# Max pass one quad further ahead, shift tile at the end of its quad, and tail side work one quad earlier

A Trainium2 kernel in raw Bass, reviewed for correctness before it was run.

## The reference

~~~python
import numpy as np
import jax
import jax.numpy as jnp
def _softmax(x, axis=-1):
    return jax.nn.softmax(x, axis=axis)
def _gelu(x):
    return jax.nn.gelu(x, approximate=True)
def _silu(x):
    return jax.nn.silu(x)
def _sigmoid(x):
    return jax.nn.sigmoid(x)
def _layernorm(x, axis=-1, eps=1e-05):
    m = jnp.mean(x, axis=axis, keepdims=True)
    v = jnp.var(x, axis=axis, keepdims=True)
    return (x - m) / jnp.sqrt(v + eps)
def _scatter_add(tgt, idx, src, axis=0):
    return tgt.at[idx].add(src)
def _segment_sum(src, seg, n):
    return jax.ops.segment_sum(src, seg, n)
kernel_name = 'mk_hybrid_d1_jaxref_r8_5dcdee'
def setup_inputs(seed: int=0):
    np.random.seed(seed)
    _w = jnp.asarray
    def _L0_attn_a_setup():
        import jax, jax.numpy as jnp
        import numpy as np
        DIM = 128
        H = 16
        HD = DIM // H // 2
        LAMBDA_INIT = 0.8 - 0.6 * float(np.exp(-0.3 * 0))
        EPS = 1e-05
        def _rms_norm(x, w, eps):
            return x * jax.lax.rsqrt(jnp.mean(jnp.square(x), axis=-1, keepdims=True) + eps) * w
        key = jax.random.key(seed)
        ks = jax.random.split(key, 9)
        B, N = (4, 512)
        return {'x': jax.random.normal(ks[0], (B, N, DIM), jnp.float32), 'w_qkv': jax.random.normal(ks[1], (3 * DIM, DIM), jnp.float32) * 0.02, 'w_proj': jax.random.normal(ks[2], (DIM, DIM), jnp.float32) * 0.02, 'b_proj': jnp.zeros((DIM,), jnp.float32), 'lambda_q1': jax.random.normal(ks[3], (HD,), jnp.float32) * 0.1, 'lambda_k1': jax.random.normal(ks[4], (HD,), jnp.float32) * 0.1, 'lambda_q2': jax.random.normal(ks[5], (HD,), jnp.float32) * 0.1, 'lambda_k2': jax.random.normal(ks[6], (HD,), jnp.float32) * 0.1, 'sub_norm_w': jnp.ones((2 * HD,), jnp.float32)}
    _L0_attn_a_in = _L0_attn_a_setup()
    def _L0_attn_b_setup():
        import jax, jax.numpy as jnp
        import numpy as np
        HID = 128
        HEADS = 16
        HEAD_DIM = HID // HEADS
        key = jax.random.key(seed)
        ks = jax.random.split(key, 6)
        N, S = (4, 512)
        scale = 1.0 / np.sqrt(HID)
        return {'x': jax.random.normal(ks[0], (N, S, HID), dtype=jnp.float32), 'Wq': jax.random.normal(ks[1], (HID, HID), dtype=jnp.float32) * scale, 'Wk': jax.random.normal(ks[2], (HID, HID), dtype=jnp.float32) * scale, 'Wv': jax.random.normal(ks[3], (HID, HID), dtype=jnp.float32) * scale, 'Wo': jax.random.normal(ks[4], (HID, HID), dtype=jnp.float32) * scale, 'bo': jnp.zeros((HID,), dtype=jnp.float32)}
    _L0_attn_b_in = _L0_attn_b_setup()
    def _L0_ffn_setup():
        import jax, jax.numpy as jnp
        import numpy as np
        TOP_K = 8
        key = jax.random.key(seed)
        ks = jax.random.split(key, 6)
        B, S, D, F, E = (2, 128, 128, 64, 64)
        x = jax.random.normal(ks[0], (B, S, D), dtype=jnp.float32)
        centroids = jax.random.normal(ks[1], (E, D), dtype=jnp.float32) * 0.05
        expert_biases = jnp.zeros((E,), dtype=jnp.float32)
        Ws_up = jax.random.normal(ks[2], (D, F), dtype=jnp.float32) / np.sqrt(D)
        Ws_down = jax.random.normal(ks[3], (F, D), dtype=jnp.float32) / np.sqrt(F)
        W_up = jax.random.normal(ks[4], (E, D, F), dtype=jnp.float32) / np.sqrt(D)
        W_down = jax.random.normal(ks[5], (E, F, D), dtype=jnp.float32) / np.sqrt(F)
        return {'x': x, 'centroids': centroids, 'expert_biases': expert_biases, 'Ws_up': Ws_up, 'Ws_down': Ws_down, 'W_up': W_up, 'W_down': W_down}
    _L0_ffn_in = _L0_ffn_setup()
    _d = {'L0_attn_a_x': _L0_attn_a_in['x'], 'L0_attn_a_w_qkv': _L0_attn_a_in['w_qkv'], 'L0_attn_a_w_proj': _L0_attn_a_in['w_proj'], 'L0_attn_a_b_proj': _L0_attn_a_in['b_proj'], 'L0_attn_a_lambda_q1': _L0_attn_a_in['lambda_q1'], 'L0_attn_a_lambda_k1': _L0_attn_a_in['lambda_k1'], 'L0_attn_a_lambda_q2': _L0_attn_a_in['lambda_q2'], 'L0_attn_a_lambda_k2': _L0_attn_a_in['lambda_k2'], 'L0_attn_a_sub_norm_w': _L0_attn_a_in['sub_norm_w'], 'L0_attn_b_Wq': _L0_attn_b_in['Wq'], 'L0_attn_b_Wk': _L0_attn_b_in['Wk'], 'L0_attn_b_Wv': _L0_attn_b_in['Wv'], 'L0_attn_b_Wo': _L0_attn_b_in['Wo'], 'L0_attn_b_bo': _L0_attn_b_in['bo'], 'L0_ffn_centroids': _L0_ffn_in['centroids'], 'L0_ffn_expert_biases': _L0_ffn_in['expert_biases'], 'L0_ffn_Ws_up': _L0_ffn_in['Ws_up'], 'L0_ffn_Ws_down': _L0_ffn_in['Ws_down'], 'L0_ffn_W_up': _L0_ffn_in['W_up'], 'L0_ffn_W_down': _L0_ffn_in['W_down']}
    _x0 = _d['L0_attn_a_x']
    _d['L0_attn_a_x'] = jax.random.normal(jax.random.fold_in(jax.random.key(seed), 1), (2, 1024, 128), dtype=_x0.dtype)
    del _x0
    return _d
def reference(L0_attn_a_x, L0_attn_a_w_qkv, L0_attn_a_w_proj, L0_attn_a_b_proj, L0_attn_a_lambda_q1, L0_attn_a_lambda_k1, L0_attn_a_lambda_q2, L0_attn_a_lambda_k2, L0_attn_a_sub_norm_w, L0_attn_b_Wq, L0_attn_b_Wk, L0_attn_b_Wv, L0_attn_b_Wo, L0_attn_b_bo, L0_ffn_centroids, L0_ffn_expert_biases, L0_ffn_Ws_up, L0_ffn_Ws_down, L0_ffn_W_up, L0_ffn_W_down):
    def _L0_attn_a_ref(x, w_qkv, w_proj, b_proj, lambda_q1, lambda_k1, lambda_q2, lambda_k2, sub_norm_w):
        import jax, jax.numpy as jnp
        import numpy as np
        DIM = 128
        H = 16
        HD = DIM // H // 2
        LAMBDA_INIT = 0.8 - 0.6 * float(np.exp(-0.3 * 0))
        EPS = 1e-05
        def _rms_norm(x, w, eps):
            return x * jax.lax.rsqrt(jnp.mean(jnp.square(x), axis=-1, keepdims=True) + eps) * w
        B, N, C = x.shape
        scale = HD ** (-0.5)
        qkv = x @ w_qkv.T
        q, k, v = jnp.split(qkv, 3, axis=-1)
        q = q.reshape(B, N, H, 2, HD)
        k = k.reshape(B, N, H, 2, HD)
        v = v.reshape(B, N, H, 2 * HD)
        lam = jnp.exp(jnp.sum(lambda_q1 * lambda_k1)) - jnp.exp(jnp.sum(lambda_q2 * lambda_k2)) + LAMBDA_INIT
        def sdpa(qi, ki):
            s = jnp.einsum('bnhd,bmhd->bhnm', qi, ki) * scale
            p = jax.nn.softmax(s, axis=-1)
            return jnp.einsum('bhnm,bmhe->bhne', p, v)
        a1 = sdpa(q[:, :, :, 0], k[:, :, :, 0])
        a2 = sdpa(q[:, :, :, 1], k[:, :, :, 1])
        o = a1 - lam * a2
        o = _rms_norm(o, sub_norm_w, EPS) * (1.0 - LAMBDA_INIT)
        o = o.transpose(0, 2, 1, 3).reshape(B, N, C)
        return o @ w_proj.T + b_proj
    def _L0_attn_b_ref(x, Wq, Wk, Wv, Wo, bo):
        import jax, jax.numpy as jnp
        import numpy as np
        HID = 128
        HEADS = 16
        HEAD_DIM = HID // HEADS
        N, S, _ = x.shape
        q = (x @ Wq).reshape(N, S, HEADS, HEAD_DIM)
        k = (x @ Wk).reshape(N, S, HEADS, HEAD_DIM)
        v = (x @ Wv).reshape(N, S, HEADS, HEAD_DIM)
        q = jnp.swapaxes(q, 1, 2)
        k = jnp.swapaxes(k, 1, 2)
        v = jnp.swapaxes(v, 1, 2)
        energy = jnp.einsum('nahd,nbhd->nab', q, k)
        attention = jax.nn.softmax(energy / np.sqrt(HEAD_DIM), axis=2)
        out = jnp.einsum('nab,nbsd->nasd', attention, v)
        out = out.reshape(N, S, HID)
        return out @ Wo + bo
    def _L0_ffn_ref(x, centroids, expert_biases, Ws_up, Ws_down, W_up, W_down):
        import jax, jax.numpy as jnp
        import numpy as np
        TOP_K = 8
        B, S, D = x.shape
        E = centroids.shape[0]
        T = B * S
        xf = x.reshape(T, D)
        shared = jax.nn.silu(xf @ Ws_up) @ Ws_down
        aff = xf @ centroids.T
        biased = aff + expert_biases
        _, idx = jax.lax.top_k(biased, TOP_K)
        sel = jnp.take_along_axis(aff, idx, axis=1)
        w = jax.nn.sigmoid(sel)
        w = w / (jnp.sum(w, axis=-1, keepdims=True) + 1e-08)
        cw = jnp.zeros((T, E), dtype=x.dtype).at[jnp.arange(T)[:, None], idx].add(w)
        h = jax.nn.silu(jnp.einsum('td,edf->etf', xf, W_up))
        y = jnp.einsum('etf,efd->etd', h, W_down)
        routed = jnp.einsum('etd,te->td', y, cw)
        return (shared + routed).reshape(B, S, D)
    x = L0_attn_a_x
    x = x + _L0_attn_a_ref(_layernorm(x, axis=-1), L0_attn_a_w_qkv, L0_attn_a_w_proj, L0_attn_a_b_proj, L0_attn_a_lambda_q1, L0_attn_a_lambda_k1, L0_attn_a_lambda_q2, L0_attn_a_lambda_k2, L0_attn_a_sub_norm_w)
    x = x + _L0_ffn_ref(_layernorm(x, axis=-1), L0_ffn_centroids, L0_ffn_expert_biases, L0_ffn_Ws_up, L0_ffn_Ws_down, L0_ffn_W_up, L0_ffn_W_down)
    x = x + _L0_attn_b_ref(_layernorm(x, axis=-1), L0_attn_b_Wq, L0_attn_b_Wk, L0_attn_b_Wv, L0_attn_b_Wo, L0_attn_b_bo)
    x = x + _L0_ffn_ref(_layernorm(x, axis=-1), L0_ffn_centroids, L0_ffn_expert_biases, L0_ffn_Ws_up, L0_ffn_Ws_down, L0_ffn_W_up, L0_ffn_W_down)
    return x
_drawn_inputs = setup_inputs
def setup_inputs(seed=0):
    import zlib
    import numpy as np
    out = dict(_drawn_inputs(seed))
    spreads = {'L0_attn_a_b_proj': (0.0, 0.1),
     'L0_attn_a_sub_norm_w': (1.0, 0.2),
     'L0_attn_b_bo': (0.0, 0.1),
     'L0_ffn_expert_biases': (0.0, 0.1)}
    factors = {'L0_attn_a_lambda_q1': 8.0,
     'L0_attn_a_lambda_k1': 8.0,
     'L0_attn_a_lambda_q2': 8.0,
     'L0_attn_a_lambda_k2': 8.0}
    for name, (base, spread) in spreads.items():
        noise = np.random.default_rng([zlib.crc32(name.encode()), seed]).standard_normal(out[name].shape)
        drawn = base * np.exp(spread * noise) if base else spread * noise
        out[name] = jnp.asarray(drawn.astype(out[name].dtype))
    for name, factor in factors.items():
        out[name] = (out[name] * factor).astype(out[name].dtype)
    return out
~~~

## The kernel before

This version passed the check below.

Parts that the change does not touch are left out, as marked.

~~~python
from contextlib import ExitStack
import numpy as np
import concourse.bass as bass
from concourse import mybir
F32 = mybir.dt.float32
F32R = mybir.dt.float32r
BF16 = mybir.dt.bfloat16
ALU = mybir.AluOpType
ACT = mybir.ActivationFunctionType
AX_X = mybir.AxisListType.X
P = 128
BATCH, SEQ, DIM = 2, 1024, 128
NT = BATCH * SEQ // P
TB = SEQ // P
TOK = BATCH * SEQ
BANK = 512
NCH = TOK // BANK
SHIFTS = 4 * BANK // P
LN_EPS = 1e-5
HEADS_A = 16
HD_A = DIM // HEADS_A // 2
SUBS = 2 * HEADS_A
R = 4
GPB = SUBS // R
NG = BATCH * GPB
VD = 2 * HD_A
SCALE_A = HD_A ** -0.5
LAMBDA_INIT = 0.8 - 0.6 * float(np.exp(-0.3 * 0))
EPS_A = 1e-5
Q_SLOTS = (0, 0, 0, 1, 2, 1)
K_SLOTS = (2, 1, 0, 0, 0, 1)
STRIP = 32
SLOTS = STRIP // HD_A
SHIFT_SLOT = SLOTS - 1
STACK_WRITES = 16 * 2 * 4
FIRST_LOADS = 16 * 2 * len(Q_SLOTS)
MAX_LOADS = 16 * 2 * R
QPG = 2 * TB
NQ = NG * QPG
LEAD = 11
BODY = 2 * QPG
HEAD_Q = 4
PRING = 4
SCORE_ORDER = (1, 3, 0, 2)
def max_tile(a):
    half, j = a // (2 * TB), a // 2 % TB
    return 2 * (j // 4) + a % 2, 4 * half + j % 4
HEADS_B = 16
HD_B = DIM // HEADS_B
SCALE_B = float(1.0 / np.sqrt(HD_B))
S0 = HEADS_B
S1 = SEQ // S0
E, F, TOPK = 64, 64, 8
PAIRS = E // 2
FULL = PAIRS // 2
WIDES = FULL + 1
LAG = 4
FPLACES = 4
HPLACES = LAG + 1
ZSLOTS = 3
GSLOTS = 3
def max_pass_items():
    index = {}
    for g in range(-LEAD, NQ):
        for key in quad_items(g):
            index[key] = len(index)
    return index
def quad_items(g):
    return [("max", g + LEAD, j) for j in range(2)] if 0 <= g + LEAD < NQ else []
def shift_at(g):
    return (g + 2) // TB if (g + 2) % TB == 0 and 0 <= (g + 2) // TB < 2 * NG else None
ITEM = max_pass_items()
def output_at(g):
    return (g - 10) // TB if g >= 10 and (g - 10) % TB == 0 and (g - 10) // TB < 2 * NG else None
def score_tiles():
    tiles = {}
    for g in range(-LEAD, NQ + 4):
        for p in range(R):
            if 0 <= g < NQ:
                tiles["score", g, p] = len(tiles)
            if p == 1 and output_at(g) is not None:
                tiles["out", output_at(g)] = len(tiles)
            if p == 1 and shift_at(g) is not None:
                tiles["shift", shift_at(g)] = len(tiles)
    return tiles
TILE = score_tiles()
TILE_NAME = list(TILE)
def exps(s, p):
    return R * s + p + 1
DVE_OUT = 2 * NG - 2
def ring_order(names):
    return {n: i for i, n in enumerate(names)}
A_ITEM = ring_order(["wT"] + [("xT", c) for c in range(NCH)] + [("va", c) for c in range(NCH)] + ["centT"])
A_LATE = A_ITEM["va", 0]
def a_bank(n):
    return n % 4 if n < A_LATE else 4 + (n - A_LATE) % 3
UP_PIECES = 8
UP_PARTS = 2 * UP_PIECES
def up_piece(s):
    k = (s - 28) // QPG
    return k if s >= 28 and (s - 28) % QPG == 0 and k < UP_PIECES else None
D_ITEM = ring_order([("qk", j, c) for c in range(NCH) for j in range(2)])
SIDE = {
    NQ - 11: [("heads_T", 0)], NQ - 10: [("proj", 0), ("stats", ("f", 0))], NQ - 9: [("norm", ("f", 0))],
    NQ - 7: [("x_T", ("f", 0))], NQ - 6: [("affinity", 0)], NQ - 5: [("top", 0)], NQ - 4: [("sum", 0)], NQ - 2: [("gate_T", 0)],
    (0, 2): [("heads_T", 1)], (0, 4): [("proj", 1), ("stats", ("f", 1))], (0, 6): [("norm", ("f", 1))],
    (0, 8): [("x_T", ("f", 1))], (0, 9): [("affinity", 1)], (0, 11): [("top", 1)], (0, 13): [("sum", 1)],
    (0, 14): [("heads", 1)], (0, 15): [("gate_T", 1)],
    (1, 2): [("heads_T", 2)], (1, 4): [("proj", 2), ("stats", ("f", 2))], (1, 5): [("y_T", 0), ("stats", ("b", 0))],
    (1, 6): [("norm", ("f", 2))], (1, 7): [("norm", ("b", 0))], (1, 8): [("x_T", ("f", 2))], (1, 9): [("affinity", 2)],
    (1, 10): [("heads_T", 3)], (1, 11): [("x_T", ("b", 0)), ("top", 2)], (1, 12): [("proj", 3), ("stats", ("f", 3))],
    (1, 13): [("sum", 2)], (1, 14): [("norm", ("f", 3))], (1, 15): [("gate_T", 2)],
    (2, 1): [("x_T", ("f", 3))], (2, 4): [("affinity", 3)], (2, 6): [("top", 3)], (2, 7): [("sum", 3)], (2, 8): [("gate_T", 3)],
    (4, 1): [("sum", 5)], (4, 3): [("gate_T", 5)],
    (6, 1): [("sum", 7)], (6, 3): [("gate_T", 7)], (6, 7): [("y_T", 5)],
    (7, 5): [("y_T", 6)],
    (8, 0): [("y_T", 7)],
}
def also(where, *items):
    SIDE[where] = SIDE.get(where, []) + list(items)
for n, b in ((2, 0), (4, 1)):
    c, f = 2 * b + 1, 2 * b + NCH
    also((n, 5), ("y_T", n - 1), ("stats", ("b", c)))
    also((n, 7), ("norm", ("b", c)))
    also((n, 9), ("x_T", ("b", c)))
    also((n, 10), ("gram", b))
    also((n, 11), ("gram_k", b))
# ... lines 128 to 134 left out
    also((n + 1, 3), ("mix_back", b))
    also((n + 1, 5), ("out_b", 2 * b), ("stats", ("f", f)))
    also((n + 1, 6), ("out_b", 2 * b + 1), ("stats", ("f", f + 1)))
    also((n + 1, 7), ("y_T", n), ("norm", ("f", f)))
    also((n + 1, 8), ("norm", ("f", f + 1)))
    also((n + 1, 9), ("x_T", ("f", f)))
    if b == 0:
        also((n + 1, 9), ("stats", ("b", 2)))
    also((n + 1, 10), ("affinity", f))
    also((n + 1, 11), ("x_T", ("f", f + 1)))
    if b == 0:
        also((n + 1, 11), ("norm", ("b", 2)))
    also((n + 1, 12), ("top", f))
    if b == 0:
        also((n + 1, 13), ("x_T", ("b", 2)))
    also((n + 1, 13), ("sum", f))
    also((n + 1, 14), ("affinity", f + 1))
    also((n + 1, 15), ("gate_T", f))
    also((n + 1, 16), ("top", f + 1))
def full_before(g):
    n, w = divmod(g, WIDES)
# ... lines 156 to 158 left out
DVE_SIDE = ("proj", "stats", "norm", "y_T", "out_b", "top", "sum")
POOL_SIDE = ("stats", "x_T", "affinity", "top", "sum", "heads")
POOL_BUSY = 6
def works(where, stages):
    return any(st[0] in stages for st in SIDE.get(where, ()))
def low_on_pool(g):
    here = divmod(g + 1, WIDES)
    if not POOL_BUSY <= g < 2 * NCH * WIDES - 5:
        return False
    if works(here, POOL_SIDE) or works(here, ("norm",)) or works(divmod(g + 2, WIDES), ("norm",)):
        return False
    return (works(here, DVE_SIDE) or here[1] % 3 == 0)
def lows_before(g, pool):
    return sum(low_on_pool(k) == pool for k in range(g))
SIDE_STEPS = sorted([k for k in SIDE if isinstance(k, int)]) + sorted([k for k in SIDE if not isinstance(k, int)])
BY_DVE = ("proj", "y_T", "out_b", "gram", "gram_k", "q_k", "energy", "mix_T", "v_mix")
BY_ACT = ("heads_T", "x_T", "affinity", "gate_T", "v_all")
SIDE_ITEMS = [(st, not isinstance(k, int)) for k in SIDE_STEPS for st in SIDE[k] if st[0] in BY_DVE + BY_ACT]
SIDE_ITEM = ring_order([st for st, _ in SIDE_ITEMS])
TAIL_SIDE = [st for st, late in SIDE_ITEMS if not late]
TAIL_ITEMS = sum(not late for _, late in SIDE_ITEMS)
FREED_DVE = ring_order([st for st, late in SIDE_ITEMS if st[0] in BY_DVE or not late])
FREED_ACT = ring_order([st for st, late in SIDE_ITEMS if st[0] in BY_ACT and late])
SIDE_ORDER = [st for st, _ in SIDE_ITEMS]
LN = ring_order([("a", c) for c in range(NCH)] + [st[1] for k in SIDE_STEPS for st in SIDE[k] if st[0] == "stats"])
TAIL_BANK, DOWN_BANK, SIDE_BANK = 1, 6, 7
def score_banks():
    wide, bank = TILE["score", NQ - LEAD + 1, 0], []
    for n in range(len(TILE)):
        bank.append(4 + n % 3 if n < wide else 3 if n == wide else bank[n - 4])
    bank[TILE["out", 2 * NG - 1]] = DOWN_BANK
    before = [max((m for m in range(max(0, n - 8), n) if bank[m] == bank[n]), default=None) for n in range(len(TILE))]
    return bank, before
SCORE_BANK, TILE_BEFORE = score_banks()
def side_bank(item):
    return TAIL_BANK if SIDE_ITEM[item] < TAIL_ITEMS else SIDE_BANK
def bank_before(item):
    n = SIDE_ITEM[item]
    return SIDE_ORDER[n - 1] if n else None
def chunk_of(key):
    return key[1] % NCH
def hybrid_layer(nc, x, w_qkv, w_proj, b_proj, lam_q1, lam_k1, lam_q2, lam_k2, sub_w,
                 w_q, w_k, w_v, w_o, b_o, cent, e_bias, ws_up, ws_down, w_up, w_down, out):
    ctx = ExitStack()
    with ctx:
        used = {}
        def sb(name, shape, dt=F32, where=ctx):
            used[where] = used.get(where, 0) + int(np.prod(shape[1:])) * (2 if dt == BF16 else 4)
            return where.enter_context(nc.sbuf_tensor(name, shape, dt))
        def sem(name):
            return ctx.enter_context(nc.semaphore(name))
        X = sb("X", [P, NT, DIM])
        XC = sb("XC", [P, NT, DIM])
        SQ = sb("SQ", [P, NT, DIM])
        XT = sb("XT", [P, TOK])
        raw = ExitStack()
        RAWU = sb("RAWU", [P, E * F], where=raw); RAWD = sb("RAWD", [P, PAIRS * DIM], where=raw)
        RAWSU = sb("RAWSU", [P, P], where=raw); RAWSD = sb("RAWSD", [P, DIM], where=raw)
        raw.close()
        WUL = sb("WUL", [P, E * F], F32R); WDL = sb("WDL", [P, PAIRS * DIM], F32R)
        WSUL = sb("WSUL", [P, P], F32R); WSDL = sb("WSDL", [P, DIM], F32R)
        WUH = sb("WUH", [P, E * F], F32R); WDH = sb("WDH", [P, PAIRS * DIM], F32R)
        WSUH = sb("WSUH", [P, P], F32R); WSDH = sb("WSDH", [P, DIM], F32R)
        ident = sb("ident", [P, P]); identb = sb("identb", [P, P], BF16)
        WT = sb("WT", [P, 4, DIM])
        CT = sb("CT", [P, E]); WVT = sb("WVT", [P, DIM])
        T8 = sb("T8", [P, HD_B]); H16 = sb("H16", [P, HEADS_B])
        BLK = sb("BLK", [P, DIM])
        WB = sb("WB", [P, 4, DIM])
        BPROJ = sb("BPROJ", [P, DIM]); BO = sb("BO", [P, DIM]); EBIAS = sb("EBIAS", [P, E])
        SUBW = sb("SUBW", [P, 2, VD])
        LAM = sb("LAM", [P, 4, HD_A]); lam_p = sb("lam_p", [P, 2, HD_A]); lam_s = sb("lam_s", [P, 2])
# ... lines 231 to 233 left out
        POWER = sb("POWER", [P, 1]); MINUS = sb("MINUS", [P, 1])
        top8 = sb("top8", [P, 4, TOPK]); wsum = sb("wsum", [P, 4]); wrec = sb("wrec", [P, 4])
        lam_e = sb("lam_e", [P, 2]); neg_lam = sb("neg_lam", [P, 1])
        VALL = XC[:].rearrange("p t c -> p (t c)").rearrange("p (g t v) -> p g t v", g=NG, t=TB)
        O = XT[:].rearrange("p (g t v) -> p g t v", g=NG, t=TB)
        kept = used[ctx]
        prep = ExitStack()
        PARTS = sb("PARTS", [P, 3, 2, TOK], BF16, where=prep)
        R1 = SQ[:].rearrange("p t c -> p (t c)").rearrange("p (j n) -> p j n", j=4)
        WQKV = sb("WQKV", [P, 3, DIM], where=prep); WPRJ = sb("WPRJ", [P, DIM], where=prep); CENT = sb("CENT", [E, DIM], where=prep)
        ZEROS = sb("ZEROS", [P, SEQ], BF16, where=prep); ONES = sb("ONES", [P, SEQ], BF16, where=prep)
        prep.close()
        attn = ExitStack()
        PR = sb("PR", [P, PRING, R, BANK], where=attn)
        KB = sb("KB", [P, 2, SEQ], BF16, where=attn)
        QB = sb("QB", [P, 2, SEQ], BF16, where=attn)
        VG = sb("VG", [P, 2, TB, 2, STRIP], where=attn)
        OTS = sb("OTS", [P, 2, BANK], where=attn)
        SHP = sb("SHP", [P, 2, R, 4, SHIFTS // R], BF16, where=attn)
        SHT = sb("SHT", [4 * SHIFTS, 2, P], BF16, where=attn)
        ZERO = sb("ZERO", [P, SHIFTS], where=attn)
        QA = sb("QA", [P, 2, R // 2, SEQ], BF16, where=attn)
        KA = sb("KA", [P, 2, R // 2, BANK], BF16, where=attn)
        NEGMAX = sb("NEGMAX", [P, 2, SHIFTS], where=attn); SHR = sb("SHR", [P, SHIFTS], where=attn)
        OSB = sb("OSB", [P, 2, 4 * R, VD + 1], where=attn)
        ORC = sb("ORC", [P, 4 * R], where=attn); ORT = sb("ORT", [P, 4 * R], where=attn); TM = sb("TM", [P, 4 * R, VD], where=attn)
        attn.close()
        HF = sb("HF", [P, FPLACES, 2, BANK])
        HH = sb("HH", [P, HPLACES, 2, BANK], F32R); HL = sb("HL", [P, HPLACES, 2, BANK], F32R)
        YS = sb("YS", [P, BANK])
        GRAM = sb("GRAM", [P, DIM]); GK = sb("GK", [P, DIM])
        QK = sb("QK", [P, DIM]); QKR = sb("QKR", [P, HEADS_B])
        EN = sb("EN", [P, HEADS_B]); en_m = sb("en_m", [P, 1]); en_s = sb("en_s", [P, 1]); en_r = sb("en_r", [P, 1])
        MIXT = sb("MIXT", [P, DIM]); MIX = sb("MIX", [P, DIM]); VMIX = sb("VMIX", [P, DIM])
        VP = sb("VP", [P, S0, S1]); RT = sb("RT", [P, SEQ])
# ... lines 269 to 271 left out
        XH = sb("XH", [P, TOK], F32R); XL = sb("XL", [P, TOK], F32R)
        CWT = sb("CWT", [E, BANK]); GATE = sb("GATE", [P, GSLOTS, 2, BANK])
        assert used[ctx] <= 207 * 1024, used[ctx]
        CH = SQ[:, TB:TB + 4, 0:E]
        AFF, BI, EX, BR = (SQ[:, j:j + 2, :].rearrange("p t c -> p (t c)").rearrange("p (t e) -> p t e", e=E)
                           for j in (TB + 4, TB + 6, 0, 2))
        PS = ctx.enter_context(nc.psum_tensor("PS", [P, 8, BANK], F32))
        q_stack = nc.dram_tensor("q_stack", (NG, R, HD_A, SLOTS, SEQ), BF16, kind="Internal").ap()
        k_stack = nc.dram_tensor("k_stack", (NG, R, HD_A, SLOTS, SEQ), BF16, kind="Internal").ap()
        gate_d = nc.dram_tensor("gate_d", (2 * NCH, E, BANK), F32, kind="Internal").ap()
        mixed_d = nc.dram_tensor("mixed_d", (BATCH, S0, HD_B, HEADS_B, S1), F32, kind="Internal").ap()
# ... lines 283 to 324 left out
        def _(sp):
# ... lines 326 to 335 left out
            def fill_shift_rows(b):
                for stack, fill in ((q_stack, ZEROS), (k_stack, ONES)):
                    rows = stack[b * GPB:(b + 1) * GPB].rearrange("g r d c n -> (g r d) c n")[:, len(Q_SLOTS):SLOTS, :]
                    sp.dma_start(rows, fill[:].unsqueeze(1).to_broadcast([P, SLOTS - len(Q_SLOTS), SEQ])).then_inc(st_w[b], 16)
            def write_parts(b, part):
                for j, (stack, slots) in enumerate(((q_stack, Q_SLOTS), (k_stack, K_SLOTS))):
# ... lines 342 to 344 left out
                    rows = stack[b * GPB:(b + 1) * GPB].rearrange("g r d c n -> (g r d) c n")[:, places[0]:places[-1] + 1:step, :]
                    sp.dma_start(rows, src.unsqueeze(1).to_broadcast([P, len(places), SEQ])).then_inc(st_w[b], 16)
            def first_rows(part):
                for tile, j, slots in ((QB, 0, Q_SLOTS), (KB, 1, K_SLOTS)):
# ... lines 349 to 421 left out
            def write_gates(n):
                sp.wait_ge(*evacuated(("gate_T", n)))
                sp.dma_start(gate_d[n], CWT[:]).then_inc(gate_w, 16)
            write_gates(0)
# ... lines 426 to 442 left out
        def _(pool):
# ... lines 444 to 492 left out
            def shift_parts(hs):
                pool.wait_ge(m_free, ITEM["max", TB * hs + TB - 1, 1] + 1)
                u = hs % 2
                top, rest = (t.rearrange("p (r t) -> p r t", r=R) for t in (NEGMAX[:, u, :], SHR[:]))
                nc.gpsimd.tensor_tensor(SHP[:, u, :, 0, :], top, ZERO[:].rearrange("p (r t) -> p r t", r=R), op=ALU.add).then_inc(sh_split, 1)
                pool.wait_ge(sh_split, (4 * hs + 1))
                nc.gpsimd.tensor_tensor(rest, top, SHP[:, u, :, 0, :], op=ALU.subtract).then_inc(sh_split, 1)
                pool.wait_ge(sh_split, (4 * hs + 2))
                nc.gpsimd.tensor_tensor(SHP[:, u, :, 1, :], rest, ZERO[:].rearrange("p (r t) -> p r t", r=R), op=ALU.add).then_inc(sh_split, 1)
# ... lines 502 to 513 left out
            nc.gpsimd.tensor_tensor(lam_s[:], lam_p[:, :, 0], lam_p[:, :, 1], op=ALU.add).then_inc(lam_in, 1)
            link(nc.gpsimd.tensor_scalar(SUBW[:], SUBW[:], 1.0 - LAMBDA_INIT, None, ALU.mult))
            shift_parts(0)
            values(0, 0)
# ... lines 518 to 521 left out
            link(nc.gpsimd.tensor_tensor(neg_lam[:], lam_e[:, 1:2], lam_e[:, 0:1], op=ALU.subtract))
            link(nc.gpsimd.tensor_scalar(neg_lam[:], neg_lam[:], -LAMBDA_INIT, None, ALU.add))
            def output(k):
                pool.wait_ge(out_ok, k + 1)
# ... lines 526 to 534 left out
                pool.wait_ge(o_step, base + 4)
                link(nc.gpsimd.tensor_scalar(each[:, :, 1], each[:, :, 1], neg_lam[:], None, ALU.mult))
                nc.gpsimd.tensor_tensor(TM[:], OSB[:, k % 2, :, 0:VD], ORC[:].unsqueeze(2).to_broadcast([P, 4 * R, VD]),
                                        op=ALU.mult).then_inc(o_step, 1)
# ... lines 539 to 556 left out
            def heads(b):
                pool.wait_ge(v_cp, NG)
                nc.gpsimd.tensor_tensor(
                    XC[:, b * TB:(b + 1) * TB, :].rearrange("p t (g v) -> p t g v", v=2 * VD),
                    O[:, b * GPB:(b + 1) * GPB, :, :].rearrange("p g t v -> p t g v"),
                    SUBW[:].rearrange("p j v -> p (j v)").unsqueeze(1).unsqueeze(1).to_broadcast([P, TB, GPB, 2 * VD]),
                    op=ALU.mult).then_inc(heads_ok, 1)
            for hs in range(1, 2 * NG):
                shift_parts(hs)
                if hs >= 2:
                    output(hs - 2)
                if hs % 2 == 0 and hs < 2 * NG - 2:
                    pool.wait_ge(av_done, TB * hs)
                    values((hs // 2 + 1) % 2, hs // 2 + 1)
                if 2 <= hs < 2 * NG - 1:
                    heads_norm(hs - 2)
                if hs == 3:
                    pool.wait_ge(ln_xn, NCH)
                    nc.gpsimd.tensor_tensor(X[:], X[:], BPROJ[:].unsqueeze(1).to_broadcast([P, NT, DIM]), op=ALU.add).then_inc(xb_ok, 1)
                if hs >= 6 and hs % 2 == 0 and hs // 2 - 3 < UP_PIECES:
                    low_up(hs // 2 - 3)
                if hs == 2 * NG - 3:
                    heads(0)
            def side(where):
                for stage, arg in SIDE.get(where, ()):
                    if stage == "heads":
                        heads(arg)
                    elif stage == "x_T" and arg[0] == "f":
                        cols = slice(chunk_of(arg) * BANK, (chunk_of(arg) + 1) * BANK)
                        pool.wait_ge(xh_ok, arg[1] + 1)
                        nc.gpsimd.tensor_tensor(XL[:, cols], XT[:, cols], XH[:, cols].bitcast(F32), op=ALU.subtract).then_inc(xl_ok, 1)
                    elif stage == "stats":
                        root_of(arg)
                    elif stage == "affinity":
                        pool.wait_ge(*evacuated(("affinity", arg)))
                        nc.gpsimd.tensor_tensor(BI, AFF, EBIAS[:].unsqueeze(1).to_broadcast([P, 4, E]), op=ALU.add).then_inc(bi_ok, 1)
                    elif stage == "top":
                        pool.wait_ge(top_ok, arg + 1)
                        pool.wait_ge(ex_ok, arg + 1)
                        nc.gpsimd.tensor_tensor(EX, EX, BR, op=ALU.mult).then_inc(picked, 1)
                    elif stage == "sum":
                        pool.wait_ge(wrec_ok, arg + 1)
                        if arg:
                            pool.wait_ge(*evacuated(("gate_T", arg - 1)))
                        nc.gpsimd.tensor_tensor(CH, EX, wrec[:].unsqueeze(2).to_broadcast([P, 4, E]), op=ALU.mult).then_inc(ch_ok, 1)
                    elif stage == "x_T":
                        tiles = X[:, 4 * arg[1]:4 * arg[1] + 4, :]
                        pool.wait_ge(ln_xn, LN[arg] + 1)
                        nc.gpsimd.tensor_tensor(tiles, tiles, BO[:].unsqueeze(1).to_broadcast([P, 4, DIM]), op=ALU.add).then_inc(x_biased, 1)
            def low(g):
                pool.wait_ge(hh_ok, g + 1)
                if g >= HPLACES:
                    pool.wait_ge(down_ok, g - HPLACES + 1)
                k, f, u = g % HPLACES, g % FPLACES, 2 if is_full(g) else 1
                nc.gpsimd.tensor_tensor(HL[:, k, 0:u, :], HF[:, f, 0:u, :], HH[:, k, 0:u, :].bitcast(F32),
                                        op=ALU.subtract).then_inc(hl_pool, 1)
            for where in range(NQ - BODY + HEAD_Q, NQ):
                side(where)
                if where == NQ - 10:
                    heads_norm(2 * NG - 3)
            for k in (2 * NG - 2, 2 * NG - 1):
                output(k)
                heads_norm(k)
            for g in range(2 * NCH * WIDES):
                n, w = divmod(g, WIDES)
                side((n, w))
                if g and low_on_pool(g - 1):
                    low(g - 1)
            if low_on_pool(2 * NCH * WIDES - 1):
                low(2 * NCH * WIDES - 1)
        @block.scalar
        def _(act):
            def evac(key, dst, src):
                n = A_ITEM[key]
                act.wait_ge(a_full, n + 1)
                nc.scalar.activation(dst, src(a_bank(n)), ACT.Copy).then_inc(a_free, 1)
            def transposed(c):
                evac(("xT", c), XT[:, c * BANK:(c + 1) * BANK], lambda n: PS[:, n, :])
            def values(c):
                b, h = c // 2, c % 2
# ... lines 637 to 686 left out
            def exp_quad(s):
                if s >= PRING:
                    act.wait_ge(av_done, s - (PRING - 1))
                for p, r in enumerate(SCORE_ORDER):
# ... lines 691 to 693 left out
                    if p == 0 and s >= 9 and (s - 9) % TB == 0 and (s - 9) // TB < DVE_OUT:
                        evac_out((s - 9) // TB)
                    if p == 1 and output_at(s) is not None and output_at(s) < DVE_OUT:
                        copy_out(output_at(s))
                if up_piece(s) is not None:
                    high_up(up_piece(s))
            def evac_out(k):
# ... lines 701 to 714 left out
            def side(where, routing=False):
                for item in SIDE.get(where, ()):
                    stage, arg = item
                    bank = side_bank(item) if item in SIDE_ITEM else None
                    if routing and (stage != "affinity" or item in TAIL_SIDE):
                        continue
                    if item in TAIL_SIDE:
                        if stage == "affinity":
                            act.wait_ge(*evacuated(item))
                            nc.scalar.activation(EX, AFF, ACT.Exp, scale=-1.0).then_inc(ex_ok, 1)
                    elif stage == "heads_T":
                        side_evac(item, XT[:, arg * BANK:(arg + 1) * BANK], PS[:, bank, :])
                    elif stage == "x_T":
                        cols = slice(chunk_of(arg) * BANK, (chunk_of(arg) + 1) * BANK)
                        act.wait_ge(side_full, SIDE_ITEM[item] + 1)
                        if arg[0] == "b" or arg[1] >= NCH:
                            act.wait_ge(xl_ok, arg[1] % NCH + 1)
                        if arg[0] == "b":
                            nc.scalar.activation(XT[:, cols], PS[:, bank, :], ACT.Copy).then_inc(side_act, 1)
                        else:
                            nc.scalar.activation(XT[:, cols], PS[:, bank, :], ACT.Copy)
                            nc.scalar.activation(XH[:, cols], PS[:, bank, :], ACT.Copy).then_inc(xh_ok, 1)
                            act.wait_ge(xh_ok, arg[1] + 1)
                            act.sem_inc(side_act, 1)
                    elif stage == "affinity":
                        if not routing:
                            side_evac(item, AFF, PS[:, bank, 0:4 * E].rearrange("p (t e) -> p t e", e=E))
                            continue
                        act.wait_ge(*evacuated(item))
                        act.wait_ge(ch_ok, arg)
                        nc.scalar.activation(EX, AFF, ACT.Sigmoid).then_inc(ex_ok, 1)
                    elif stage == "gate_T":
                        act.wait_ge(gate_w, 16 * arg)
                        side_evac(item, CWT[:], PS[0:E, bank, :])
# ... lines 749 to 765 left out
            def high(g):
                if g >= HPLACES:
                    act.wait_ge(down_ok, g - HPLACES + 1)
                if is_full(g):
                    act.wait_ge(hf_ok, full_before(g) + 1)
                else:
                    act.wait_ge(silu_ok, g + 1)
                k, f, u = g % HPLACES, g % FPLACES, 2 if is_full(g) else 1
# ... lines 774 to 807 left out
        def _(dve):
            nsteps = [0]
            def link(ins):
                nsteps[0] += 1
                ins.then_inc(dve_step, 1)
                dve.wait_ge(dve_step, nsteps[0])
            def stats(key):
                n, c = LN[key], chunk_of(key)
                for t in range(4):
# ... lines 817 to 820 left out
                link(last)
                nc.vector.tensor_scalar(ln_ve[:, n % 2, :], ln_mv[:, n % 2, :, 1], LN_EPS, None, ALU.add).then_inc(ln_var, 1)
            def norm(key):
                n, c = LN[key], chunk_of(key)
                dve.wait_ge(ln_r_ok, n + 1)
# ... lines 826 to 920 left out
            def side(where):
                for item in SIDE.get(where, ()):
# ... lines 923 to 938 left out
                    elif stage in ("proj", "out_b"):
# ... lines 940 to 942 left out
                        else:
                            dve.wait_ge(x_biased, arg + 1)
                        nc.vector.tensor_tensor(tiles, tiles, PS[:, bank, :], op=ALU.add).then_inc(side_dve, 1)
                    elif stage == "y_T":
                        tiles = X[:, 4 * (arg % NCH):4 * (arg % NCH) + 4, :].rearrange("p t c -> p (t c)")
                        nc.vector.tensor_tensor(tiles, tiles, PS[:, bank, :], op=ALU.add).then_inc(side_dve, 1)
                    elif stage == "stats":
                        c = chunk_of(arg)
# ... lines 951 to 982 left out
                    elif stage == "energy":
                        link(nc.vector.tensor_reduce(en_m[:], PS[:, bank, 0:HEADS_B], axis=AX_X, op=ALU.max))
                        nc.vector.tensor_scalar(EN[:], PS[:, bank, 0:HEADS_B], en_m[:], None, ALU.subtract).then_inc(side_dve, 1)
                        dve.wait_ge(*evacuated(item))
                        dve.sem_inc(en_in, 1)
# ... lines 988 to 1020 left out
        def _(pe):
            mm = nc.tensor.matmul
            def ring(key, items, full, free, put):
                n = items[key]
                if n >= 4:
                    pe.wait_ge(free, n - 3)
                put(a_bank(n) if items is A_ITEM else 4 + n % 4).then_inc(full, 1)
            def transposes(tiles):
                def put(n):
                    for j, t in enumerate(tiles):
# ... lines 1031 to 1090 left out
            def m_items(which):
                for key in which:
# ... lines 1093 to 1115 left out
                    last.then_inc(m_full, 1)
            def shift_tile(hs):
                n = TILE["shift", hs]
                bank_free(n)
                pe.wait_ge(sh_split, 4 * (hs + 1))
# ... lines 1121 to 1123 left out
            def bank_free(n):
                before = TILE_BEFORE[n]
                if before is not None:
                    kind, *at = TILE_NAME[before]
                    if kind == "score":
                        pe.wait_ge(p_ready, exps(*at))
                    elif kind == "out":
                        pe.wait_ge(out_ok, at[0] + 1)
                    else:
                        pe.wait_ge(sht_ok, at[0] + 1)
                elif SCORE_BANK[n] == 3:
                    pe.wait_ge(m_free, ITEM["max", NQ - 1, 1] + 1)
            def scores(s, p):
                n, q = TILE["score", s, p], s % QPG
# ... lines 1138 to 1156 left out
            def weighted_values(s, h):
# ... lines 1158 to 1164 left out
                    pe.wait_ge(v_cp, s // QPG + 1)
                if mt == 0 and s:
                    pe.wait_ge(o_evac, s // TB)
                cols = slice(h * BANK // 2, (h + 1) * BANK // 2) if mt else slice(0, BANK)
                for r in range(R):
                    last = mm(PS[STRIP * r:STRIP * (r + 1), 7, cols], VG[:, u, mt, r // 2, :], PR[:, s % PRING, r, cols],
                              start=mt == 0, stop=mt == TB - 1 and h == 1)
                if h:
                    last.then_inc(av_done, 1)
            def quad(s):
                items = quad_items(s)
                scored, valued = s >= 0, s >= 1
                if scored:
                    scores(s, 0)
                m_items(items[:1])
                if scored:
                    scores(s, 1)
                if output_at(s) is not None:
                    out_tile(output_at(s))
                if valued:
                    weighted_values(s - 1, 0)
                if shift_at(s) is not None:
                    shift_tile(shift_at(s))
                if scored:
                    scores(s, 2)
                m_items(items[1:2])
                if scored:
                    scores(s, 3)
                if s >= NQ - BODY + HEAD_Q:
                    side(s)
                if valued:
                    weighted_values(s - 1, 1)
            def side(where):
                for item in SIDE.get(where, ()):
                    stage, arg = item
                    bank = side_bank(item) if item in SIDE_ITEM else None
                    if item not in SIDE_ITEM:
                        continue
                    before = bank_before(item)
                    if before is not None:
                        pe.wait_ge(*evacuated(before))
                    elif SIDE_ITEM[item] == 0:
                        pe.wait_ge(m_free, ITEM["max", NQ - 1, 1] + 1)
                    if stage == "heads_T":
                        pe.wait_ge(heads_ok, arg // 2 + 1)
                        last = transposes([XC[:, 4 * arg + j, :] for j in range(4)])(bank)
                    elif stage == "proj":
                        pe.wait_ge(*evacuated(("heads_T", arg)))
                        last = tokens(XT, WT[:, 3, :], arg)(bank)
                    elif stage == "x_T":
                        c = chunk_of(arg)
                        pe.wait_ge(ln_xn, LN[arg] + 1)
                        last = transposes([XC[:, 4 * c + j, :] for j in range(4)])(bank)
                    elif stage == "affinity":
                        pe.wait_ge(*evacuated(("x_T", ("f", arg))))
                        for j in range(4):
                            t = 4 * (arg % NCH) + j
                            last = mm(PS[:, bank, j * E:(j + 1) * E], XT[:, t * P:(t + 1) * P], CT[:], start=True, stop=True)
                    elif stage == "gate_T":
                        pe.wait_ge(ch_ok, arg + 1)
                        for j in range(4):
# ... lines 1226 to 1249 left out
                    elif stage == "v_all":
                        pe.wait_ge(*evacuated(("v_mix", arg // 2)))
                        pe.wait_ge(*evacuated(("x_T", ("b", arg))))
                        last = chunk(VMIX[:], arg)(bank)
                    elif stage == "out_b":
# ... lines 1255 to 1261 left out
            def up(g):
                n, w = divmod(g, WIDES)
                cols = slice(n % NCH * BANK, (n % NCH + 1) * BANK)
                if g >= ZSLOTS:
                    before = g - ZSLOTS
                    if is_full(before):
                        pe.wait_ge(hf_ok, full_before(before) + 1)
                    else:
                        pe.wait_ge(silu_ok, before + 1)
                for u in range(2 if w < FULL else 1):
                    j = 2 * w + u
                    wh, wl = (WUH[:, j * P:(j + 1) * P], WUL[:, j * P:(j + 1) * P]) if w < FULL else (WSUH[:], WSUL[:])
                    last = split3(PS[:, 2 * (g % ZSLOTS) + u, :], wh, wl, XH[:, cols], XL[:, cols], True, True)
                last.then_inc(z_full, 1)
            def down(g):
                n, w = divmod(g, WIDES)
                k = g % HPLACES
                if w == 0 and n:
                    pe.wait_ge(y_evac, n)
                pe.wait_ge(hh_ok, g + 1)
                if low_on_pool(g):
                    pe.wait_ge(hl_pool, lows_before(g + 1, True))
                else:
                    pe.wait_ge(hl_ok, lows_before(g + 1, False))
                for u in range(2 if w < FULL else 1):
                    j = 2 * w + u
                    wh, wl = (WDH[:, j * DIM:(j + 1) * DIM], WDL[:, j * DIM:(j + 1) * DIM]) if w < FULL else (WSDH[:], WSDL[:])
                    last = split3(PS[:, DOWN_BANK, :], wh, wl, HH[:, k, u, :], HL[:, k, u, :], j == 0, w == FULL)
                last.then_inc(down_ok, 1)
            for s in range(-LEAD, NQ):
                if s == -2:
                    pe.wait_ge(a_free, len(A_ITEM))
                quad(s)
            pe.wait_ge(w_lo, 3 + UP_PIECES)
            pe.wait_ge(xl_ok, 1)
            pe.wait_ge(*evacuated(("gate_T", 0)))
            up(0)
            for h in range(2):
                weighted_values(NQ - 1, h)
            up(1)
            out_tile(2 * NG - 1)
            for g in range(2 * NCH * WIDES):
                n, w = divmod(g, WIDES)
                if g == LAG:
                    pe.wait_ge(out_ok, 2 * NG)
                side((n, w))
                if w == 0 and n:
                    pe.wait_ge(xl_ok, n + 1)
                if g > 1:
                    up(g)
                if g >= LAG:
                    down(g - LAG)
# ... lines 1314 to 1316 left out
_INS = ["L0_attn_a_x", "L0_attn_a_w_qkv", "L0_attn_a_w_proj", "L0_attn_a_b_proj", "L0_attn_a_lambda_q1",
# ... lines 1318 to 1320 left out
_OUTS = [((BATCH, SEQ, DIM), "float32")]
def kernel(**inputs):
# ... lines 1323 to 1328 left out
    for name in _INS:
        a = _np.ascontiguousarray(inputs[name])
        arrays[f"in_{name}_dram"] = a
        args.append(nc.dram_tensor(f"in_{name}_dram", a.shape, _mybir.dt.from_np(a.dtype), kind="ExternalInput").ap())
    for i, (shape, dtype) in enumerate(_OUTS):
        dt = _mybir.dt.from_np(_np.dtype(dtype))
        args.append(nc.dram_tensor(f"out_{i}_dram", shape, dt, kind="ExternalOutput").ap())
# ... lines 1336 to 1339 left out
~~~

## The change

The max pass now runs twelve quads ahead of the score pass instead of eleven. The transpose that turns each half's maxima into shift rows is issued three quads before its scores and behind the quad's last score tile, so the shift rows have more time to arrive and the transpose no longer splits the score stream. Because the max pass ends one quad sooner, bank 3 joins the score ring sooner, and the first chunk's projection, norm and routing work in the tail also starts a quad earlier.

~~~diff
--- before.py
+++ after.py
@@ -36,9 +36,9 @@
 FIRST_LOADS = 16 * 2 * len(Q_SLOTS)
 MAX_LOADS = 16 * 2 * R
 QPG = 2 * TB
 NQ = NG * QPG
-LEAD = 11
+LEAD = 12
 BODY = 2 * QPG
 HEAD_Q = 4
 PRING = 4
 SCORE_ORDER = (1, 3, 0, 2)
@@ -67,9 +67,9 @@
     return index
 def quad_items(g):
     return [("max", g + LEAD, j) for j in range(2)] if 0 <= g + LEAD < NQ else []
 def shift_at(g):
-    return (g + 2) // TB if (g + 2) % TB == 0 and 0 <= (g + 2) // TB < 2 * NG else None
+    return (g + 3) // TB if (g + 3) % TB == 0 and 0 <= (g + 3) // TB < 2 * NG else None
 ITEM = max_pass_items()
 def output_at(g):
     return (g - 10) // TB if g >= 10 and (g - 10) % TB == 0 and (g - 10) // TB < 2 * NG else None
 def score_tiles():
@@ -79,10 +79,10 @@
             if 0 <= g < NQ:
                 tiles["score", g, p] = len(tiles)
             if p == 1 and output_at(g) is not None:
                 tiles["out", output_at(g)] = len(tiles)
-            if p == 1 and shift_at(g) is not None:
-                tiles["shift", shift_at(g)] = len(tiles)
+        if shift_at(g) is not None:
+            tiles["shift", shift_at(g)] = len(tiles)
     return tiles
 TILE = score_tiles()
 TILE_NAME = list(TILE)
 def exps(s, p):
@@ -100,10 +100,10 @@
     k = (s - 28) // QPG
     return k if s >= 28 and (s - 28) % QPG == 0 and k < UP_PIECES else None
 D_ITEM = ring_order([("qk", j, c) for c in range(NCH) for j in range(2)])
 SIDE = {
-    NQ - 11: [("heads_T", 0)], NQ - 10: [("proj", 0), ("stats", ("f", 0))], NQ - 9: [("norm", ("f", 0))],
-    NQ - 7: [("x_T", ("f", 0))], NQ - 6: [("affinity", 0)], NQ - 5: [("top", 0)], NQ - 4: [("sum", 0)], NQ - 2: [("gate_T", 0)],
+    NQ - 12: [("heads_T", 0)], NQ - 11: [("proj", 0), ("stats", ("f", 0))], NQ - 10: [("norm", ("f", 0))],
+    NQ - 8: [("x_T", ("f", 0))], NQ - 7: [("affinity", 0)], NQ - 6: [("top", 0)], NQ - 5: [("sum", 0)], NQ - 3: [("gate_T", 0)],
     (0, 2): [("heads_T", 1)], (0, 4): [("proj", 1), ("stats", ("f", 1))], (0, 6): [("norm", ("f", 1))],
     (0, 8): [("x_T", ("f", 1))], (0, 9): [("affinity", 1)], (0, 11): [("top", 1)], (0, 13): [("sum", 1)],
     (0, 14): [("heads", 1)], (0, 15): [("gate_T", 1)],
     (1, 2): [("heads_T", 2)], (1, 4): [("proj", 2), ("stats", ("f", 2))], (1, 5): [("y_T", 0), ("stats", ("b", 0))],
@@ -611,9 +611,9 @@
                 nc.gpsimd.tensor_tensor(HL[:, k, 0:u, :], HF[:, f, 0:u, :], HH[:, k, 0:u, :].bitcast(F32),
                                         op=ALU.subtract).then_inc(hl_pool, 1)
             for where in range(NQ - BODY + HEAD_Q, NQ):
                 side(where)
-                if where == NQ - 10:
+                if where == NQ - 11:
                     heads_norm(2 * NG - 3)
             for k in (2 * NG - 2, 2 * NG - 1):
                 output(k)
                 heads_norm(k)
@@ -1182,15 +1182,15 @@
                 if output_at(s) is not None:
                     out_tile(output_at(s))
                 if valued:
                     weighted_values(s - 1, 0)
-                if shift_at(s) is not None:
-                    shift_tile(shift_at(s))
                 if scored:
                     scores(s, 2)
                 m_items(items[1:2])
                 if scored:
                     scores(s, 3)
+                if shift_at(s) is not None:
+                    shift_tile(shift_at(s))
                 if s >= NQ - BODY + HEAD_Q:
                     side(s)
                 if valued:
                     weighted_values(s - 1, 1)
@@ -1288,9 +1288,9 @@
                     wh, wl = (WDH[:, j * DIM:(j + 1) * DIM], WDL[:, j * DIM:(j + 1) * DIM]) if w < FULL else (WSDH[:], WSDL[:])
                     last = split3(PS[:, DOWN_BANK, :], wh, wl, HH[:, k, u, :], HL[:, k, u, :], j == 0, w == FULL)
                 last.then_inc(down_ok, 1)
             for s in range(-LEAD, NQ):
-                if s == -2:
+                if s == 9 - LEAD:
                     pe.wait_ge(a_free, len(A_ITEM))
                 quad(s)
             pe.wait_ge(w_lo, 3 + UP_PIECES)
             pe.wait_ge(xl_ok, 1)
~~~

## The check

The check is the build for the chip, then a run in the instruction-level simulator with its race detector on. The run must end, and the outputs must be finite and agree with the reference within bounds. The ways it can end:

A. it passes
B. a data race: two accesses to the same memory (SBUF, PSUM or DRAM) that nothing orders, a PSUM bank conflict among them
C. a semaphore race: a wait that different increments can meet, or an increment or clear that is not ordered with a wait and can change what the wait sees
D. deadlock or hang: instructions wait on each other for ever, whether the build finds the cycle, the simulator stops, or the run times out
E. NaN or inf turns up in an output or on the way
F. wrong values: finite, but they differ from the reference by more than the check allows
G. a read of memory that was never written or still holds another tile's data, or an access out of bounds
H. the build refuses the kernel: no space, an operand or instruction that the hardware rules do not allow, or a check of the builder such as low-precision accumulation
I. the chip stops the program with an error

## The review, before the run

Constants: `TB`=8, `QPG`=16, `NG`=16, `NQ`=256.

**Max pass against shift.** The last max item of half hs was at quad 8hs-4 and is now at 8hs-5. Its shift tile moves from 8hs-2 to 8hs-3, so the two-quad distance is kept. `shift_tile` still waits for `sh_split >= 4*(hs+1)`. Before `shift_parts(hs)`, Pool can be held by `av_done >= 8(hs-1)` in `values`, which PE meets in quad 8hs-8. No cycle.

**Tile numbering against PE order.** `score_tiles` now puts the shift after all four scores. `quad` issues scores 0, 1, out, scores 2, 3, shift. Out tiles fall on quads ≡ 2 mod 8 and shifts on ≡ 5, so they never meet. Order and numbers agree.

**Bank reuse after the shift (least trusted).** With three banks, the tile that reuses the shift's bank was score (g+1, 0). It is now (g+1, 2), and it waits for `sht_ok`. That wait stands before `m_items(items[1:2])` of quad g+1. The evacuation must therefore come before the second max of quad g+1 in its engine's stream. The old order needed it even sooner, before the first max of g+1. An evacuation keyed on `shift_at(g)` satisfies this. An evacuation inside quad g ahead of the second max also works, since the second max matmul waits only for an older ring slot. The evacuating code is not shown; a hard-coded quad there could hang.

**Double buffers.**
- `NEGMAX[:, u]` is rewritten for hs+2 from quad 8hs+4. PE passed shift hs at 8hs-3 after Pool's `sh_split`, so m_full carries the order.
- `SHP[:, u]` is rewritten after the max items of quad 8hs+11, long after the transpose.
- `SHT` for hs+2 is written after quad 8hs+13, behind scores that needed the DMA of hs.
- `QA`/`KA` hold two groups and the lead of 12 is below 16.

**Start.** The first quad is -12. `s == 9 - LEAD` is -3, exactly the quad of shift 0, as -2 was before. The `a_free` wait still precedes the first use of banks 4 to 6.

**Wide banks.** The last max items are at quad 243 and `wide` is score (245, 0), tile 1041. It takes bank 3 behind the `m_free` wait. The following tiles take 4, 5, 6, 3 and so on. Shift 31 is wide+4 in bank 3, behind score (245, 0). Out 30 is wide+23 in bank 6. Out 31 is wide+46, forced to bank 6, and waits for score (255, 1). `up(1)` and `up(2)` reuse banks 2 to 5 after the last weighted values. `down` waits for `out_ok >= 2 * NG`.

**Tail side work.** The int keys all move by one and `SIDE_ITEM` order is unchanged, so the evacuation counts hold. heads_T at 244 waits for the final `m_free`, so bank 1 is free. `heads(0)` runs in Pool's stage 29. Pool reaches `root_of` after `output(29)`, whose out tile is in quad 242.

x_T at 248 now precedes the last weighted values of half 30, but PE waits there only for the norm and the earlier evacuation. Affinity at 249 stands ahead of `weighted_values(248, 1)`, which needs the accumulator's evacuation. The old x_T stood in that same place, so an evacuation order that worked before still works. ACT's Exp waits for affinity one quad earlier and depends on nothing later.

**Aliases.** `XT[:, 0:512]` overlays groups 0 to 3 of `O`, already consumed by `heads(0)`. By size, `XH`, `XL` and `CWT` lie past the attention buffers. The routing scratch in `SQ` is idle by then.

**Numerics.** No arithmetic, shape or dtype changes.

Remaining doubt is hidden SP, DVE and ACT code that might hold an old quad number. The visible uses go through `LEAD`, `shift_at` and `SIDE`, apart from Pool's `where == NQ - 11`, which the change moves itself.

A 77%, B 6%, C 2%, D 10%, E 1%, F 2%, G 1%, H 1%, I 0%

Forecast: A

## The result

The version passed the check. It also gave the right result on a Trainium2 chip.

## An earlier try

An earlier version of this change failed with a data race:

~~~text
PsumBankConflict: PSUM bank conflict (core 0): PE WRITE(PS) and the earlier Activation READ(PS) both use PSUM bank 4, partitions 0-31, and nothing orders them: the earlier instruction is Activation instruction #27 and engine PE is only synchronized with Activation instructions through #25. Two engines may not access one 2048-byte PSUM bank within the same 32-partition quadrant at the same time, reads included and whether or not their bytes overlap (here partitions 0-127 on Activation and 0-63 on PE): the bank is one single-ported RAM per partition and the hardware does not arbitrate. On trn2 the NEFF runs to completion and NRT reports TRAINIUM_NC_ERROR_TYPE_PSUM_COLLISION (NRT_EXEC_COMPLETED_WITH_ERR, code 1004), a colliding read can return corrupted data and a colliding Activation or DVE write is mostly dropped; measured for every pairing of a PE write, an Activation read or write and a DVE read or write in one block, clean across quadrants and across banks. Order the two with a semaphore wait, or put them on different banks. (neuron-cc's scheduler fences such pairs, in a pass concourse does not run; Tile serializes the accesses to each PSUM bank.)
[cut]
~~~

From that version to this one:

~~~diff
--- before.py
+++ after.py
@@ -1283,19 +1283,19 @@
                     pe.wait_ge(hl_pool, lows_before(g + 1, True))
                 else:
                     pe.wait_ge(hl_ok, lows_before(g + 1, False))
                 for u in range(2 if w < FULL else 1):
                     j = 2 * w + u
                     wh, wl = (WDH[:, j * DIM:(j + 1) * DIM], WDL[:, j * DIM:(j + 1) * DIM]) if w < FULL else (WSDH[:], WSDL[:])
                     last = split3(PS[:, DOWN_BANK, :], wh, wl, HH[:, k, u, :], HL[:, k, u, :], j == 0, w == FULL)
                 last.then_inc(down_ok, 1)
             for s in range(-LEAD, NQ):
-                if s == -2:
+                if s == 9 - LEAD:
                     pe.wait_ge(a_free, len(A_ITEM))
                 quad(s)
             pe.wait_ge(w_lo, 3 + UP_PIECES)
             pe.wait_ge(xl_ok, 1)
             pe.wait_ge(*evacuated(("gate_T", 0)))
             up(0)
             for h in range(2):
                 weighted_values(NQ - 1, h)
             up(1)
~~~

## Which parts matter

Each of these was run through the same check:

- the change without its part at lines 40 to 40 (from `LEAD = 11`) of the kernel before: failed with a data race ("PsumBankConflict: PSUM bank conflict (core 0): PE WRITE(PS) and the earlier Activation READ(PS) both use PSUM bank 4, partitions 0-31, and nothing orders them: the earlier instruction is Activation instruction #27 and engine PE is only synchronized with Activation instructions through #25. Two engines may not access one 2048-byte PSUM bank within the same 32-partition quadrant at the same time, reads included and whether or not their bytes overlap (here partitions 0-127 on Activation and 0-63 on PE): the bank is one single-ported RAM per partition and th")
- the change without its part at lines 71 to 71 (from `return (g + 2) // TB if (g + 2) % TB == 0 and 0 <= (g + 2) // TB < 2 *`) of the kernel before: passed the check
- the change without its part at lines 83 to 105 (from `if p == 1 and shift_at(g) is not None:`) of the kernel before: produced NaN or inf ("NonfiniteError: PS has 20 nan elements, 0.244140625%")

## Why

**The first shift tile and bank 4 (the place the runs decide).** `score_tiles` gives no score or output tile a number before quad 0, so shift 0 is tile 0. `score_banks` puts it in bank `4 + 0 % 3`, which is bank 4. `TILE_BEFORE[0]` is `None` and the bank is not 3, so `bank_free(0)` emits no wait at all.

The prologue uses the same bank. With `A_LATE` at 5, `a_bank` sends `("va", 0)` and `("va", 3)` to bank 4, and ACT reads them in `evac`. `shift_tile` also waits for `sh_split`, but Pool's split does not show that ACT has read every prologue bank. The wait that covers this is `pe.wait_ge(a_free, len(A_ITEM))`, ten evacuations.

With `(g + 3) // TB`, shift 0 falls in quad -3. With `LEAD = 12`, `9 - LEAD` is -3, and the wait stands before `quad(s)` in the loop. The wait therefore precedes the write.

The small slip was tried. The earlier version kept `if s == -2:`, so quad -3 ran first and the tool reported a PE write to bank 4 against an ACT read. The PE side covered partitions 0-63, which matches the `4 * SHIFTS` = 64 rows of `SHT`.

The run without the `LEAD` part fails with the same message for the same reason: with 11, `9 - LEAD` is -2 again while the shift stays at -3. That run does not show that eleven quads of lead are too few. The run that keeps `(g + 2)` passes: the shift is then in quad -2, after the wait at -3. So moving the shift a quad earlier is not needed to pass the check; it does oblige the wait to move with it.

**Tile numbers against issue order.** `quad` now issues `shift_tile` after `scores(s, 3)`, and `score_tiles` numbers it after all four scores. The run that left out lines 83 to 105 kept the new issue order with the old numbering, and ended with `NonfiniteError`. That part also holds the two `SIDE` rows, so the run does not separate the two.

The numbering is the likelier cause: 20 elements are 0.244140625% of 8192, which is 64 rows by 128 columns, the size of one half's part of `SHT`. In that mix the per-bank order of tiles still comes out right, because the shift and the two scores issued before it lie in different banks. If the readers wait for a count of finished tiles equal to the tile number plus one, a score's increment would release the shift's reader before the shift is written. The lines with those waits are left out, so this is an inference. Old `SIDE` rows with the new Pool position of `heads_norm` were not run alone.

**Input of the shift.** The last max item of half hs is in quad 8hs+7-12, that is 8hs-5. The shift is in 8hs-3, as far behind as before. `shift_tile` still waits for `sh_split >= 4 * (hs + 1)`, so a late split costs time and not correctness.

**Bank reuse after a shift.** In the three-bank ring the next user of the shift's bank is score 2 of the next scored quad (quad 0 for shift 0), and `bank_free` makes it wait for `sht_ok`.

**Bank 3 and the tail.** `wide` follows `LEAD` and becomes score (245, 0), behind `m_free` for the last max item, which is in quad 243. The first side item, now in quad 244, waits for the same count. The side keys move by one but keep their order, so `SIDE_ITEM` and its counts stay the same.

The evidence does not settle whether the `SIDE` move and the Pool move each hold alone.

## On a chip

The version also gave the right result on a Trainium2 chip, so repetition, other inputs and speed stay open, and no timing is shown. The Trainium skill's page "PSUM — Partial Sum Buffer" says that the hardware does not arbitrate a bank collision: the run goes to its end, with an error status and possibly wrong data. An ordering that held by timing alone could pass once, which is why the `a_free` wait matters beyond a single good run.

## The review in hindsight

The forecast of A was right. Two steps carried it: "`s == 9 - LEAD` is -3, exactly the quad of shift 0, as -2 was before", and "Order and numbers agree". The first is exactly the point on which the earlier try and the run without the `LEAD` part failed. The second is one of the two things undone in the run that ended in NaN.

A thin place is the start. The review's least trusted place was the reuse of the shift's bank, where it feared a hang behind the `sht_ok` wait because the evacuating code is not shown; that was a fair doubt. It gave the start three sentences. It did not note that `TILE_BEFORE` is `None` for tile 0, so that the `a_free` wait is what keeps the first shift off bank 4 while ACT still reads it. Counting that out would have shown that the order against ACT's reads at the start rests on that one wait.

## What to carry to other kernels

When a software-pipelined stage moves to an earlier trip, look for literal trip numbers that guard its first use, and check that the guard still comes before it. The first tile in each bank of a ring has no predecessor in the ring, so a wait table built from the ring gives it nothing; where earlier code used that bank, check that a separate wait covers it. When a tile is issued at another point of a trip, move its place in the numbering with it. When reading a run with one part left out, check whether another part depends on the same constant, as `9 - LEAD` did here, before saying what the part was needed for.
